# First layer-norm statistics moved from VectorE bn_stats to a centring block in the QKV matmul plus ScalarE squares, with the pipeline schedule shifted to match

A Trainium2 kernel in raw Bass, reviewed for correctness before it was run.

## The reference

~~~python
import numpy as np
import jax
import jax.numpy as jnp
def _softmax(x, axis=-1):
    return jax.nn.softmax(x, axis=axis)
def _gelu(x):
    return jax.nn.gelu(x, approximate=True)
def _silu(x):
    return jax.nn.silu(x)
def _sigmoid(x):
    return jax.nn.sigmoid(x)
def _layernorm(x, axis=-1, eps=1e-05):
    m = jnp.mean(x, axis=axis, keepdims=True)
    v = jnp.var(x, axis=axis, keepdims=True)
    return (x - m) / jnp.sqrt(v + eps)
def _scatter_add(tgt, idx, src, axis=0):
    return tgt.at[idx].add(src)
def _segment_sum(src, seg, n):
    return jax.ops.segment_sum(src, seg, n)
kernel_name = 'mk_seq_preln_d1_jaxref_r8_cb44a8'
def setup_inputs(seed: int=0):
    np.random.seed(seed)
    _w = jnp.asarray
    def _L0_attn_setup():
        import jax, jax.numpy as jnp
        import numpy as np
        FEATS = 128
        HEAD = 16
        HEAD_DIM = FEATS // HEAD
        EPS = 1e-12
        def _l2norm(t):
            n = jnp.sqrt(jnp.sum(t * t, axis=-1, keepdims=True))
            return t / jnp.maximum(n, EPS)
        key = jax.random.key(seed)
        ks = jax.random.split(key, 10)
        s = 0.02
        inp = {'x': jax.random.normal(ks[0], (4, 256, FEATS), dtype=jnp.float32), 'Wq': jax.random.normal(ks[1], (FEATS, FEATS), dtype=jnp.float32) * s, 'bq': jnp.zeros((FEATS,), dtype=jnp.float32), 'Wk': jax.random.normal(ks[2], (FEATS, FEATS), dtype=jnp.float32) * s, 'bk': jnp.zeros((FEATS,), dtype=jnp.float32), 'Wv': jax.random.normal(ks[3], (FEATS, FEATS), dtype=jnp.float32) * s, 'bv': jnp.zeros((FEATS,), dtype=jnp.float32), 'Wo': jax.random.normal(ks[4], (FEATS, FEATS), dtype=jnp.float32) * s, 'bo': jnp.zeros((FEATS,), dtype=jnp.float32), 'm': jnp.full((HEAD,), 0.5, dtype=jnp.float32)}
        return inp
    _L0_attn_in = _L0_attn_setup()
    def _L0_ffn_setup():
        import jax, jax.numpy as jnp
        import numpy as np
        B, S, H = (2, 256, 128)
        N, F, SF, K = (16, 128, 512, 1)
        key = jax.random.key(seed)
        ks = jax.random.split(key, 7)
        std = 0.02
        return {'hidden_states': jax.random.normal(ks[0], (B, S, H), dtype=jnp.float32), 'router_w': jax.random.normal(ks[1], (N, H), dtype=jnp.float32) * std, 'gate_up_proj': jax.random.normal(ks[2], (N, H, 2 * F), dtype=jnp.float32) * std, 'down_proj': jax.random.normal(ks[3], (N, F, H), dtype=jnp.float32) * std, 'shared_gate_w': jax.random.normal(ks[4], (SF, H), dtype=jnp.float32) * std, 'shared_up_w': jax.random.normal(ks[5], (SF, H), dtype=jnp.float32) * std, 'shared_down_w': jax.random.normal(ks[6], (H, SF), dtype=jnp.float32) * std}
    _L0_ffn_in = _L0_ffn_setup()
    _d = {'L0_attn_x': _L0_attn_in['x'], 'L0_attn_Wq': _L0_attn_in['Wq'], 'L0_attn_bq': _L0_attn_in['bq'], 'L0_attn_Wk': _L0_attn_in['Wk'], 'L0_attn_bk': _L0_attn_in['bk'], 'L0_attn_Wv': _L0_attn_in['Wv'], 'L0_attn_bv': _L0_attn_in['bv'], 'L0_attn_Wo': _L0_attn_in['Wo'], 'L0_attn_bo': _L0_attn_in['bo'], 'L0_attn_m': _L0_attn_in['m'], 'L0_ffn_router_w': _L0_ffn_in['router_w'], 'L0_ffn_gate_up_proj': _L0_ffn_in['gate_up_proj'], 'L0_ffn_down_proj': _L0_ffn_in['down_proj'], 'L0_ffn_shared_gate_w': _L0_ffn_in['shared_gate_w'], 'L0_ffn_shared_up_w': _L0_ffn_in['shared_up_w'], 'L0_ffn_shared_down_w': _L0_ffn_in['shared_down_w']}
    _x0 = _d['L0_attn_x']
    _d['L0_attn_x'] = jax.random.normal(jax.random.fold_in(jax.random.key(seed), 1), (4, 1024, 128), dtype=_x0.dtype)
    del _x0
    return _d
def reference(L0_attn_x, L0_attn_Wq, L0_attn_bq, L0_attn_Wk, L0_attn_bk, L0_attn_Wv, L0_attn_bv, L0_attn_Wo, L0_attn_bo, L0_attn_m, L0_ffn_router_w, L0_ffn_gate_up_proj, L0_ffn_down_proj, L0_ffn_shared_gate_w, L0_ffn_shared_up_w, L0_ffn_shared_down_w):
    def _L0_attn_ref(x, Wq, bq, Wk, bk, Wv, bv, Wo, bo, m):
        import jax, jax.numpy as jnp
        import numpy as np
        FEATS = 128
        HEAD = 16
        HEAD_DIM = FEATS // HEAD
        EPS = 1e-12
        def _l2norm(t):
            n = jnp.sqrt(jnp.sum(t * t, axis=-1, keepdims=True))
            return t / jnp.maximum(n, EPS)
        b, n, f = x.shape
        def proj(W, bias):
            y = x @ W + bias
            return y.reshape(b, n, HEAD, HEAD_DIM).transpose(0, 2, 1, 3)
        q = _l2norm(proj(Wq, bq))
        k = _l2norm(proj(Wk, bk))
        v = proj(Wv, bv)
        sim = jnp.einsum('bhid,bhjd->bhij', q, k)
        sigma_m = jax.nn.sigmoid(m).reshape(1, HEAD, 1, 1)
        scaling = jnp.asarray(n, dtype=x.dtype) ** sigma_m
        attn = sim / scaling
        out = jnp.einsum('bhij,bhjd->bhid', attn, v)
        out = out.transpose(0, 2, 1, 3).reshape(b, n, f)
        return out @ Wo + bo
    def _L0_ffn_ref(hidden_states, router_w, gate_up_proj, down_proj, shared_gate_w, shared_up_w, shared_down_w):
        import jax, jax.numpy as jnp
        import numpy as np
        B, S, H = (2, 256, 128)
        N, F, SF, K = (16, 128, 512, 1)
        b, s, h = hidden_states.shape
        hidden = hidden_states.reshape(-1, h)
        t = hidden.shape[0]
        logits = hidden @ router_w.T
        top_vals, top_idx = jax.lax.top_k(logits, K)
        scores = jnp.full_like(logits, -jnp.inf)
        scores = scores.at[jnp.arange(t)[:, None], top_idx].set(top_vals)
        scores = jax.nn.sigmoid(scores.astype(jnp.float32)).astype(hidden.dtype)
        routed_in = hidden[None, :, :] * scores.T[:, :, None]
        gate_up = jnp.einsum('nth,nhf->ntf', routed_in, gate_up_proj)
        gate, up = jnp.split(gate_up, 2, axis=-1)
        routed_out = jnp.einsum('ntf,nfh->nth', up * jax.nn.silu(gate), down_proj)
        expert_sum = routed_out.sum(axis=0)
        shared = jax.nn.silu(hidden @ shared_gate_w.T) * (hidden @ shared_up_w.T) @ shared_down_w.T
        return (shared + expert_sum).reshape(b, s, h)
    x = L0_attn_x
    x = x + _L0_attn_ref(_layernorm(x, axis=-1), L0_attn_Wq, L0_attn_bq, L0_attn_Wk, L0_attn_bk, L0_attn_Wv, L0_attn_bv, L0_attn_Wo, L0_attn_bo, L0_attn_m)
    x = x + _L0_ffn_ref(_layernorm(x, axis=-1), L0_ffn_router_w, L0_ffn_gate_up_proj, L0_ffn_down_proj, L0_ffn_shared_gate_w, L0_ffn_shared_up_w, L0_ffn_shared_down_w)
    return x
_drawn_inputs = setup_inputs
def setup_inputs(seed=0):
    import zlib
    import numpy as np
    out = dict(_drawn_inputs(seed))
    spreads = {'L0_attn_bq': (0.0, 0.392),
     'L0_attn_bk': (0.0, 0.1),
     'L0_attn_bv': (0.0, 0.1),
     'L0_attn_bo': (0.0, 0.1),
     'L0_attn_m': (0.5, 0.6)}
    factors = {'L0_ffn_router_w': 8.0,
     'L0_ffn_gate_up_proj': 8.0,
     'L0_ffn_down_proj': 8.0,
     'L0_ffn_shared_gate_w': 4.85,
     'L0_ffn_shared_up_w': 4.812,
     'L0_ffn_shared_down_w': 4.825}
    for name, (base, spread) in spreads.items():
        noise = np.random.default_rng([zlib.crc32(name.encode()), seed]).standard_normal(out[name].shape)
        drawn = base * np.exp(spread * noise) if base else spread * noise
        out[name] = jnp.asarray(drawn.astype(out[name].dtype))
    for name, factor in factors.items():
        out[name] = (out[name] * factor).astype(out[name].dtype)
    return out
~~~

## The kernel before

This version passed the check below.

Parts that the change does not touch are left out, as marked.

~~~python
from contextlib import ExitStack
import numpy as np
import concourse.bass as bass
from concourse import mybir
ALU = mybir.AluOpType
ACT = mybir.ActivationFunctionType
AX = mybir.AxisListType
F32 = mybir.dt.float32
F32R = mybir.dt.float32r
I32 = mybir.dt.int32
P = 128
def build_block(nc, x, xt, Wq, bq, Wk, bk, Wv, bv, Wo, bo, m, router_t, gate_up, down, gate_t, up_t, down_t, out):
    B, S, D = x.shape
    HEADS = m.shape[0]
    HD = D // HEADS
    E, _, F2 = gate_up.shape
    F = F2 // 2
    SF = gate_t.shape[1]
    T = B * S
    NT = T // P
    TB = S // P
    Q = 4
    NQ = NT // Q
    QB = TB // Q
    KC = SF // P
    NW = NT + E - 1
    NG = -(-NW // Q)
    SPARE = E - 1
    CAP = T + P
    ROW = D + 4
    XRING = 3
    QKV = 3 * D
    QRING = 2
    RING = 3
    YRING = 3
    EPS = 1e-5
    EC = 4
    C1 = 2
    assert D == P and F == P and QB == 2 and NG == 12 and KC == 4
    x_slots = nc.dram_tensor("x_slots", (E * CAP + SPARE * P, ROW), F32, kind="Internal").ap()
    y_slots = nc.dram_tensor("y_slots", (NW * P, D), F32, kind="Internal").ap()
    x_rows = x.rearrange("b (j p) d -> p (b j) d", p=P)
    out_rows = out.rearrange("b (j p) d -> p (b j) d", p=P)
    with ExitStack() as ctx:
        def sb(name, shape, dt=F32):
            return ctx.enter_context(nc.sbuf_tensor(name, shape, dt))
        def sem(name):
            return ctx.enter_context(nc.semaphore(name))
        xres = sb("xres", [P, NT, D])
        h_rows = sb("h_rows", [P, NT, ROW])
        with nc.sbuf_tensor("hT_whole", [P, 2, T], F32) as hT_whole:
            pass
        hT = sb("hT", [P, 2, T], F32R)
        st1 = sb("st1", [P, NT, 6])
        mv1 = sb("mv1", [P, NT, 2])
        rs1 = sb("rs1", [P, NT])
        nm2 = sb("nm2", [P, NT])
        st2 = sb("st2", [P, NT, 6])
        mv2 = sb("mv2", [P, NT, 2])
        rs2 = sb("rs2", [P, NT])
        w_o = sb("w_o", [P, D])
        ident = sb("ident", [P, P])
        before = sb("before", [P, P])
        ones = sb("ones", [P, P])
        before_r = sb("before_r", [P, P], F32R)
        ones_r = sb("ones_r", [P, P], F32R)
        eps_col = sb("eps_col", [P, 1])
        zero_col = sb("zero_col", [P, 1])
        zero_rows = sb("zero_rows", [P, ROW])
        sgT = sb("sgT", [P, 2, SF], F32R)
        suT = sb("suT", [P, 2, SF], F32R)
        sdT = sb("sdT", [P, 2, KC * D], F32R)
        w_gu = sb("w_gu", [P, 2, E, F2], F32R)
# ... lines 74 to 82 left out
        tally = sb("tally", [P, E])
        pos = sb("pos", [P, NT], I32)
        tot_i = sb("tot_i", [P, E], I32)
        count = sb("count", [P, E])
# ... lines 87 to 99 left out
        win = sb("win", [P, 2])
        win_e = sb("win_e", [1, NG * Q], I32)
        win_row = sb("win_row", [1, NG * Q], I32)
        gpos = sb("gpos", [P, NT], I32)
        with ExitStack() as attention:
            def sb_a(name, shape, dt=F32):
                return attention.enter_context(nc.sbuf_tensor(name, shape, dt))
            xT = sb_a("xT", [P, T])
            w_raw = sb_a("w_raw", [P, 2, EC, F2])
            qkv = sb_a("qkv", [P, QRING, Q, QKV])
            sq = sb_a("sq", [P, 2, Q, D])
            qT = sb_a("qT", [P, RING, Q * P])
            ss = sb_a("ss", [P, 2, 2, Q * HEADS])
            rn = sb_a("rn", [P, 2, 2, Q * HEADS])
            vkm = sb_a("vkm", [P, 2, D])
            wb = sb_a("wb", [P, 2, D])
            w_qkv = sb_a("w_qkv", [P, QKV])
            b_qkv = sb_a("b_qkv", [P, QKV])
            center = sb_a("center", [P, P])
            w_c = sb_a("w_c", [P, QKV])
            bo_in = sb_a("bo_in", [2, D])
            bo_hi = sb_a("bo_hi", [2, D], F32R)
            bo_pick = sb_a("bo_pick", [2, 2])
            bo_part = sb_a("bo_part", [2, D])
            bo_r = sb_a("bo_r", [2, Q, D], F32R)
            m_col = sb_a("m_col", [P, 1])
            m_tmp = sb_a("m_tmp", [P, 4])
            head_mask = sb_a("head_mask", [P, D])
            rw_in = sb_a("rw_in", [P, E])
            sg_in = sb_a("sg_in", [P, SF])
            su_in = sb_a("su_in", [P, SF])
            sd_in = sb_a("sd_in", [P, KC, D])
        sg_act = sb("sg_act", [P, 2, 512])
        s_act = sb("s_act", [P, 2, 512])
        s_spl = sb("s_spl", [P, 2, 2, 512], F32R)
        yT = sb("yT", [P, 512])
        move = sb("move", [P, NT, E])
        moved = sb("moved", [P, 3, NT])
        rest = sb("rest", [P, NT])
        xgT = sb("xgT", [P, XRING, 2, Q * P], F32R)
        eg_act = sb("eg_act", [P, 2, Q, F])
# ... lines 141 to 143 left out
        bank = [ctx.enter_context(nc.psum_tensor(f"bank{i}", [P, 512], F32)) for i in range(4)]
        pair = ctx.enter_context(nc.psum_tensor("quad_banks", [P, 4, 512], F32))
        ps_hT, ps_qy, ps_vk, ps_log = bank
        ps_yT, ps_y = bank[2], bank[1]
        ps_gT, ps_aT, ps_yg = bank[3], bank[0], bank[1]
        ld_x = [sem(f"ld_x{c}") for c in range(NQ)]
        ld_xT = [sem(f"ld_xT{c}") for c in range(NQ)]
        ld_we = [sem(f"ld_we{n}") for n in range(E // EC)]
# ... lines 152 to 159 left out
        m_step = sem("m_step")
        var1, std1, rstd1 = sem("var1"), sem("std1"), sem("rstd1")
        center_rdy, wc_mm, wc_rdy, bo_rdy = sem("center_rdy"), sem("wc_mm"), sem("wc_rdy"), sem("bo_rdy")
        qkv_mm, qkv_sb, sq_done, ss_done = sem("qkv_mm"), sem("qkv_sb"), sem("sq_done"), sem("ss_done")
        ssum, nrm, rn_rdy = sem("ssum"), sem("nrm"), sem("rn_rdy")
        v_rdy, q_rdy = sem("v_rdy"), sem("q_rdy")
# ... lines 166 to 186 left out
        block = ctx.enter_context(nc.Block())
        def tiles(c):
            return range(Q * c, Q * c + Q)
        SPLIT_STEPS = (1, 2, 3, 4)
        def live(c):
            return 0 <= c < NQ
        def windows(q):
# ... lines 194 to 196 left out
        def rank_cols(c):
            at = ps_vk[:, 2 * D:] if 4 <= c < NQ - 1 else ps_log[:, 2 * Q * E:]
            return at[:, 0:(1 + Q) * E].rearrange("p (j e) -> p j e", e=E)
        def gate_up_banks(par):
# ... lines 201 to 227 left out
        def _(sp):
            for c in range(NQ):
                sp.dma_start(xT[:, Q * P * c:Q * P * c + Q * P], xt[:, Q * P * c:Q * P * c + Q * P]
                             ).then_inc(ld_xT[c], 16)
                sp.dma_start(xres[:, Q * c:Q * c + Q, :], x_rows[:, Q * c:Q * c + Q, :]).then_inc(ld_x[c], 16)
                if c == 0:
                    for n, b in enumerate((bq, bk, bv)):
# ... lines 235 to 252 left out
            def load_windows(q):
                rows = of_windows(q, win_row, mybir.EngineType.SP, E * CAP + (SPARE - 1) * P)
                for j, n in enumerate(windows(q)):
                    sp.dma_start(h_rows[:, n % NT, :], x_slots[bass.ds(rows[j], P), :]).then_inc(xg_ld[q % NQ], 16)
            sp.wait_ge(win_rdy, 1)
            for landed in scat:
                sp.wait_ge(landed, 16 * NT // 2)
            for q in range(NQ):
                load_windows(q)
# ... lines 262 to 274 left out
        def _(pool):
# ... lines 276 to 306 left out
            g.iota(slot_no[:], pattern=[[0, 1]], base=0, channel_multiplier=1,
                   allow_small_or_imprecise_dtypes=True).then_inc(k_ids, 1)
            def scale_heads(c, col, kind, done):
                pool.wait_ge(rn_rdy, c + 1)
# ... lines 311 to 318 left out
            def split_lo(n):
                e = slice(n * EC, n * EC + EC)
                pool.wait_ge(we_hi, n + 1)
                g.tensor_tensor(w_gu[:, 1, e, :], w_raw[:, n % 2], w_gu[:, 0, e, :].bitcast(F32), ALU.subtract
# ... lines 323 to 327 left out
            def scatter(c, half):
                if half == 0:
                    pool.wait_ge(pos_rdy, c + 1)
                if half == 0 and c == 0:
                    pool.wait_ge(zero_st, 16 * 2)
                for t in tiles(c)[2 * half:2 * half + 2]:
                    if t >= 2:
                        pool.wait_ge(scat[t % 2], 16 * (t // 2))
                    g.indirect_dma_start(out=x_slots, out_offset=bass.IndirectOffsetOnAxis(ap=pos[:, t:t + 1], axis=0),
                                         in_=h_rows[:, t, :], in_offset=None).then_inc(scat[t % 2], 16)
            def scale_rows(q):
                n = windows(q)
                r = q % NQ
                rows = h_rows[:, Q * r:Q * r + len(n), 0:D]
                pool.wait_ge(xg_tanh, q + 1)
                g.tensor_scalar(score[:, r], squash[:, r], 0.5, 0.5, ALU.mult, ALU.add).then_inc(xg_score, 1)
                pool.wait_ge(xg_score, q + 1)
                g.tensor_tensor(rows, rows, score[:, r, 0:len(n)].unsqueeze(2).broadcast_to([P, len(n), D]), ALU.mult
                                ).then_inc(xg_rdy, 1)
            for s in range(NQ):
                if live(s - 5):
                    scatter(s - 5, 0)
                    scatter(s - 5, 1)
# ... lines 351 to 368 left out
            for stored in y_st:
                pool.wait_ge(stored, 16 * NG // YRING)
            for t in range(NT):
                if t >= 2:
                    pool.wait_ge(gath[t % 2], 16 * (t // 2))
                g.indirect_dma_start(out=h_rows[:, t, 0:D], out_offset=None, in_=y_slots,
                                     in_offset=bass.IndirectOffsetOnAxis(ap=gpos[:, t:t + 1], axis=0)
                                     ).then_inc(gath[t % 2], 16)
        @block.scalar
        def _(act):
            a = nc.scalar
            act.dma_start(m_col[:], m.unsqueeze(1).broadcast_to([HEADS, HD])).then_inc(ld_m, 16)
            for dst, src in ((w_qkv[:, 0:D], Wq), (w_qkv[:, D:2 * D], Wk), (w_qkv[:, 2 * D:QKV], Wv)):
                act.dma_start(dst, src).then_inc(ld_wa, 16)
            act.dma_start(bo_in[:], bo.partition_broadcast(2)).then_inc(ld_bo, 16)
            act.wait_ge(ld_m, 16)
            act.wait_ge(k_col, 1)
            a.activation(m_tmp[:, 0:1], m_col[:], ACT.Exp, bias=zero_col[:], scale=-1.0).then_inc(ach, 1)
            act.wait_ge(m_step, 1)
            a.activation(m_tmp[:, 3:4], m_tmp[:, 2:3], ACT.Exp, bias=zero_col[:],
                         scale=-float(np.log(S))).then_inc(ach, 1)
            def std(dst, mv, var, done, c):
                t = slice(Q * c, Q * c + Q)
                act.wait_ge(var, c + 1)
                a.activation(dst[:, t], mv[:, t, 1], ACT.Sqrt, bias=eps_col[:], scale=1.0).then_inc(done, 1)
            def norm_h(c):
                act.wait_ge(rstd2, c + 1)
                for t in tiles(c):
                    last = a.activation(h_rows[:, t, 0:D], xres[:, t, :], ACT.Identity, bias=nm2[:, t:t + 1],
                                        scale=rs2[:, t:t + 1])
                last.then_inc(h_rdy, 1)
            def take_x1(c):
                act.wait_ge(y_mm, c + 1)
                a.copy(xres[:, Q * c:Q * c + Q, :], ps_qy[:].rearrange("p (j d) -> p j d", d=D)).then_inc(x1_rdy, 1)
            def take_hT(c):
                act.wait_ge(hT_mm, c + 1)
                a.copy(hT_raw(c), ps_hT[:]).then_inc(hT_raw_rdy, 1)
            def hT_hi(c):
                act.wait_ge(hT_raw_rdy, c + 1)
                a.copy(hT[:, 0, 512 * c:512 * c + 512], hT_raw(c)).then_inc(hT_hi_rdy, 1)
            def square(c):
                act.wait_ge(qkv_sb, 2 * (c + 1))
                if c >= 1:
                    act.wait_ge(ss_done, c)
                a.activation(sq[:], qkv[:, c % QRING, :, 0:2 * D].rearrange("p j (r d) -> p r j d", r=2), ACT.Square).then_inc(sq_done, 1)
            def head_norms(c):
                act.wait_ge(ssum, c + 1)
                if c >= 2:
                    act.wait_ge(q_rdy, c - 1)
                a.activation(rn[:, c % 2], ss[:, c % 2], ACT.Sqrt).then_inc(nrm, 1)
            def qT_copy(c):
                act.wait_ge(qT_mm, c + 1)
                if c >= RING:
                    act.wait_ge(y_mm, c - RING + 1)
                a.copy(qT[:, c % RING], ps_qy[:]).then_inc(qT_sb, 1)
            def wb_copy(b):
                act.wait_ge(wb_mm, b + 1)
                if b >= 2:
                    act.wait_ge(y_mm, QB * (b - 1))
                a.copy(wb[:, b % 2], ps_vk[:, D:2 * D]).then_inc(wb_rdy, 1)
            def split_hi(n):
                act.wait_ge(ld_we[n], 16)
                a.copy(w_gu[:, 0, n * EC:n * EC + EC, :], w_raw[:, n % 2]).then_inc(we_hi, 1)
            def weights_hi(n):
                act.wait_ge(ld_ws[n], 16)
                w, raw = ((sgT, sg_in[:]), (suT, su_in[:]), (sdT, sd_in[:].rearrange("p k d -> p (k d)")))[n]
                a.copy(w[:, 0], raw).then_inc(ws_hi, 1)
            def silu_shared(c, k):
                act.wait_ge(s_gu_mm, c * KC + k + 1)
                a.activation(sg_act[:, k % 2], pair[:, 2 * (k % 2)], ACT.Silu).then_inc(s_silu, 1)
            def hi_shared(c, k):
                act.wait_ge(s_act_rdy, c * KC + k + 1)
                if c * KC + k >= 2:
                    act.wait_ge(s_dn_mm, c * KC + k - 1)
                a.copy(s_spl[:, k % 2, 0], s_act[:, k % 2]).then_inc(s_hi, 1)
            def yT_copy(c):
                act.wait_ge(s_dn_mm, (c + 1) * KC)
                a.copy(yT[:], ps_yT[:]).then_inc(yT_sb, 1)
            act.wait_ge(wc_mm, 1)
            a.copy(w_c[:], pair[:, 0, 0:QKV]).then_inc(wc_rdy, 1)
            act.wait_ge(k_ones, 1)
            a.copy(ones_r[:], ones[:])
            act.wait_ge(k_pool, 2)
            a.copy(before_r[:], before[:]).then_inc(k_ones, 1)
            std(rs1, mv1, var1, std1, 0)
            std(rs1, mv1, var1, std1, 1)
            for s in range(NQ):
                if 1 <= s < 4:
                    weights_hi(s - 1)
                if s in SPLIT_STEPS:
                    split_hi(SPLIT_STEPS.index(s))
                if live(s - 3):
                    take_x1(s - 3)
                square(s)
                if live(s - 4):
                    take_hT(s - 4)
                if live(s - 3):
                    std(rs2, mv2, var2, std2, s - 3)
                if live(s - 1):
                    qT_copy(s - 1)
                head_norms(s)
                if live(s - 3):
                    norm_h(s - 3)
                if live(s - 4):
                    hT_hi(s - 4)
                if live(s - 1) and (s - 1) % 2:
                    wb_copy((s - 1) // 2)
                if live(s + 2):
                    std(rs1, mv1, var1, std1, s + 2)
            take_x1(5)
            take_hT(4)
            std(rs2, mv2, var2, std2, 5)
            qT_copy(7)
            wb_copy(3)
            norm_h(5)
            take_x1(6)
            take_hT(5)
            std(rs2, mv2, var2, std2, 6)
            norm_h(6)
            take_x1(7)
            take_hT(6)
            std(rs2, mv2, var2, std2, 7)
            norm_h(7)
            act.wait_ge(we_lo, E // EC)
            silu_shared(0, 0)
            take_hT(7)
            silu_shared(0, 1)
# ... lines 496 to 518 left out
            def tanh_rows(q):
# ... lines 520 to 522 left out
                if q >= NQ:
                    act.wait_ge(xg_rdy, q - NQ + 1)
                a.activation(squash[:, r, 0:n], h_rows[:, Q * r:Q * r + n, D], ACT.Tanh, scale=0.5).then_inc(xg_tanh, 1)
            def x_hi(q):
                n = len(windows(q)) * P
                act.wait_ge(gT_mm, q + 1)
                if q >= XRING:
                    act.wait_ge(e_gu_mm, q - XRING + 1)
                a.copy(xgT[:, q % XRING, 0, 0:n], ps_gT[:, 0:n]).then_inc(gT_hi, 1)
            def silu_experts(q):
                n = len(windows(q))
# ... lines 534 to 539 left out
            def take_y(q):
                n = len(windows(q))
                act.wait_ge(e_dn_mm, q + 1)
                if q >= YRING:
                    act.wait_ge(y_st[q % YRING], 16 * (q // YRING))
                a.copy(yg[:, q % YRING, 0:n], ps_yg[:].rearrange("p (j d) -> p j d", d=D)[:, 0:n]).then_inc(yg_rdy, 1)
            def x_hi_and_tanh(q):
                if q == 0:
# ... lines 548 to 558 left out
            over_windows(x_hi_and_tanh, silu_experts, nothing, take_y, lead, lambda k: silu_shared(C1, k))
            shared(C1, NQ)
            end_shared(NQ)
        @block.vector
        def _(dve):
            v = nc.vector
            links = [0]
            def link(ins):
                links[0] += 1
                ins.then_inc(dch, 1)
                dve.wait_ge(dch, links[0])
            def stats(c, st, mv, done):
                for t in tiles(c):
                    last = v.bn_stats(st[:, t, :], xres[:, t, :])
                link(last)
                for t in tiles(c):
                    last = v.bn_aggr(mv[:, t, :], st[:, t, :])
                last.then_inc(done, 1)
            def x_stats(c):
                dve.wait_ge(ld_x[c], 16)
                stats(c, st1, mv1, var1)
            def x_scales(c):
                t = slice(Q * c, Q * c + Q)
                dve.wait_ge(std1, c + 1)
                v.reciprocal(rs1[:, t], rs1[:, t]).then_inc(rstd1, 1)
            def h_scales(c):
                t = slice(Q * c, Q * c + Q)
                dve.wait_ge(std2, c + 1)
                link(v.reciprocal(rs2[:, t], rs2[:, t]))
                v.scalar_tensor_tensor(out=nm2[:, t], in0=mv2[:, t, 0], scalar=-1.0, in1=rs2[:, t], op0=ALU.mult,
                                       op1=ALU.mult).then_inc(rstd2, 1)
            def take_qkv(c):
                if c == 0:
                    dve.wait_ge(ld_b, 16 * 3)
                dve.wait_ge(rstd1, c + 1)
                if c >= QRING:
                    dve.wait_ge(qT_mm, c - QRING + 1)
                    dve.wait_ge(vk_mm, c - QRING + 1)
                for j, t in enumerate(tiles(c)):
                    if j % 2 == 0:
                        dve.wait_ge(qkv_mm, 2 * c + j // 2 + 1)
                    last = v.scalar_tensor_tensor(out=qkv[:, c % QRING, j, :], in0=pair[:, j, 0:QKV],
                                                  scalar=rs1[:, t:t + 1], in1=b_qkv[:], op0=ALU.mult, op1=ALU.add)
                    if j % 2:
                        last.then_inc(qkv_sb, 1)
            def head_sums(c):
                dve.wait_ge(sq_done, c + 1)
                if c >= 2:
                    dve.wait_ge(nrm, c - 1)
                v.tensor_reduce(ss[:, c % 2], sq[:].rearrange("p r j (n d) -> p r (j n) d", d=HD), AX.X, ALU.add
                                ).then_inc(ss_done, 1)
                dve.wait_ge(ss_done, c + 1)
                v.tensor_scalar(ss[:, c % 2], ss[:, c % 2], 1e-24, None, ALU.max).then_inc(ssum, 1)
            def inv_norms(c):
                dve.wait_ge(nrm, c + 1)
# ... lines 614 to 619 left out
            def x1_stats(c):
                dve.wait_ge(x1_rdy, c + 1)
                stats(c, st2, mv2, var2)
            def split_bo():
                dve.wait_ge(ld_bo, 16)
                dve.wait_ge(k_pool, 2)
                link(v.tensor_copy(bo_hi[:], bo_in[:]))
                link(v.tensor_scalar(bo_part[:], bo_in[:], bo_pick[:, 1:2], None, ALU.mult))
                wide = [2, Q, D]
                v.scalar_tensor_tensor(out=bo_r[:], in0=bo_hi[:].bitcast(F32).unsqueeze(1).broadcast_to(wide),
                                       scalar=bo_pick[:, 0:1], in1=bo_part[:].unsqueeze(1).broadcast_to(wide),
                                       op0=ALU.mult, op1=ALU.add).then_inc(bo_rdy, 1)
            def choose(c):
                top = h_rows[:, Q * c:Q * c + Q, D]
# ... lines 634 to 647 left out
                if c + 1 < NQ:
                    dve.wait_ge(hot_rdy, c + 1)
                    link(v.tensor_reduce(tally[:], hot[:, c].bitcast(F32).rearrange("p j e -> p e j"), AX.X, ALU.add))
                    v.tensor_copy(hot[:, c + 1, 0, :], tally[:]).then_inc(tally_rdy, 1)
            def place(c):
                t = slice(Q * c, Q * c + Q)
                rank = rank_cols(c)
                dve.wait_ge(rank_mm, c + 1)
                if c >= 1:
                    dve.wait_ge(pos_rdy, c)
                v.tensor_tensor(here[:], rank[:, 0:Q, :], hot[:, c, 1:1 + Q, :].bitcast(F32), ALU.mult
                                ).then_inc(rank_read, 1)
                dve.wait_ge(rank_read, c + 1)
                v.tensor_reduce(pos[:, t], here[:], AX.X, ALU.max).then_inc(pos_rdy, 1)
            def act_shared(c, k):
                dve.wait_ge(s_silu, c * KC + k + 1)
                if c * KC + k >= 2:
                    dve.wait_ge(s_spl_rdy, c * KC + k - 1)
                v.tensor_tensor(s_act[:, k % 2], pair[:, 2 * (k % 2) + 1], sg_act[:, k % 2], ALU.mult
                                ).then_inc(s_act_rdy, 1)
            def lo_shared(c, k):
                dve.wait_ge(s_hi, c * KC + k + 1)
                v.tensor_tensor(s_spl[:, k % 2, 1], s_act[:, k % 2], s_spl[:, k % 2, 0].bitcast(F32), ALU.subtract
                                ).then_inc(s_spl_rdy, 1)
            dve.wait_ge(k_id, 1)
            v.tensor_scalar(center[:], ident[:], -1.0 / D, None, ALU.add).then_inc(center_rdy, 1)
            x_stats(0)
            dve.wait_ge(ach, 1)
            link(v.tensor_scalar(m_tmp[:, 1:2], m_tmp[:, 0:1], 1.0, None, ALU.add))
            v.reciprocal(m_tmp[:, 2:3], m_tmp[:, 1:2]).then_inc(m_step, 1)
            split_bo()
            x_stats(1)
            x_scales(0)
            for s in range(NQ):
                take_qkv(s)
                if s == 0:
                    dve.wait_ge(ach, 2)
                    dve.wait_ge(k_pool, 2)
                    link(v.tensor_scalar(head_mask[:], head_mask[:], m_tmp[:, 3:4], None, ALU.mult))
                if live(s - 3):
                    x1_stats(s - 3)
                head_sums(s)
                if live(s - 3):
                    h_scales(s - 3)
                if live(s - 1) and (s - 1) % 2:
                    mask_vk((s - 1) // 2)
                if live(s - 4):
                    choose(s - 4)
                inv_norms(s)
                if live(s + 1):
                    x_scales(s + 1)
                if live(s + 2):
                    x_stats(s + 2)
                if live(s - 4):
                    place(s - 4)
            x1_stats(5)
            mask_vk(3)
            h_scales(5)
            choose(4)
            place(4)
            x1_stats(6)
            h_scales(6)
            choose(5)
            x1_stats(7)
            h_scales(7)
            place(5)
            choose(6)
            place(6)
            choose(7)
            act_shared(0, 0)
            place(7)
            act_shared(0, 1)
            total = rank_cols(NQ - 1)[:, Q, :]
            link(v.scalar_tensor_tensor(out=tot_i[:], in0=total, scalar=float(P - 1), in1=base[:], op0=ALU.add,
                                        op1=ALU.subtract))
            v.engine_nop().then_inc(rank_read, 1)
            link(v.tensor_scalar(til_i[:], tot_i[:], P.bit_length() - 1, None, ALU.logical_shift_right))
            link(v.tensor_copy(til[:], til_i[:]))
            v.tensor_scalar(count[:], tot_i[:], -float(P - 1), None, ALU.add)
            link(v.tensor_tensor_scan(til_end[:], ones[:, 0:E], til[:], 0.0, ALU.mult, ALU.add))
            v.tensor_tensor(first[:], til_end[:], til[:], ALU.subtract)
            v.tensor_scalar(jump[:], til[:], -float(P), float(CAP), ALU.mult, ALU.add)
            v.scalar_tensor_tensor(out=slack[:], in0=til[:], scalar=-float(P), in1=count[:], op0=ALU.mult, op1=ALU.add)
            link(v.tensor_scalar(past[:], til_end[:], slot_no[:], None, ALU.is_le))
            v.tensor_reduce(past_n[:], past[:], AX.X, ALU.add)
            link(v.scalar_tensor_tensor(out=inner[:], in0=first[:], scalar=slot_no[:], in1=past[:], op0=ALU.is_lt,
                                        op1=ALU.subtract))
            v.tensor_scalar(win[:, 0:1], past_n[:], float(E - 1), float(D), ALU.min, ALU.mult)
            v.tensor_tensor(past[:], past[:], jump[:], ALU.mult)
            link(v.tensor_tensor(inner[:], inner[:], slack[:], ALU.mult))
            v.tensor_reduce(past_jump[:], past[:], AX.X, ALU.add)
            link(v.tensor_reduce(extra[:], inner[:], AX.X, ALU.add))
            link(v.scalar_tensor_tensor(out=past_jump[:], in0=slot_no[:], scalar=float(P), in1=past_jump[:], op0=ALU.mult,
                                        op1=ALU.add))
            v.tensor_tensor(win[:, 1:2], past_jump[:], extra[:], ALU.add).then_inc(win_set, 1)
            lo_shared(0, 0)
            dve.wait_ge(win_mm, 1)
# ... lines 745 to 750 left out
            def add_experts(c):
# ... lines 752 to 754 left out
                r = xres[:, Q * c:Q * c + Q, :]
                v.tensor_tensor(r, r, h_rows[:, Q * c:Q * c + Q, 0:D], ALU.add).then_inc(fin, 1)
            def add_shared(c):
                dve.wait_ge(yT_mm, c + 1)
                r = xres[:, Q * c:Q * c + Q, :]
                v.tensor_tensor(r, ps_y[:].rearrange("p (j d) -> p j d", d=D), r, ALU.add).then_inc(y_free, 1)
            def shared(lo, hi):
                if lo > 0:
# ... lines 763 to 804 left out
            def return_rows():
                link(v.scalar_tensor_tensor(out=shift[:], in0=first[:], scalar=float(P), in1=base[:], op0=ALU.mult,
                                            op1=ALU.subtract))
                for n, per_expert in enumerate((shift, base, slack)):
                    for c in range(NQ):
                        last = v.tensor_tensor(move[:, Q * c:Q * c + Q, :], hot[:, c, 1:1 + Q, :].bitcast(F32),
                                               per_expert[:].unsqueeze(1).broadcast_to([P, Q, E]), ALU.mult)
                    link(last)
                    link(v.tensor_reduce(moved[:, n], move[:], AX.X, ALU.add))
                link(v.tensor_tensor(rest[:], pos[:], moved[:, 1], ALU.subtract))
                link(v.scalar_tensor_tensor(out=rest[:], in0=rest[:], scalar=float(P), in1=moved[:, 2], op0=ALU.is_ge,
                                            op1=ALU.mult))
                link(v.tensor_tensor(rest[:], moved[:, 0], rest[:], ALU.subtract))
                v.tensor_tensor(gpos[:], pos[:], rest[:], ALU.add).then_inc(gpos_rdy, 1)
            def nothing(q):
                pass
            def lead(k):
                if k == 2:
                    add_shared(C1 - 1)
            shared(0, C1)
            lo_shared(C1 - 1, KC - 1)
            over_windows(x_lo, act_experts, copy_actT, nothing, lead, lambda k: act_shared(C1, k))
            shared(C1, NQ)
            end_shared(NQ)
            for c in range(NQ - C1 - 2, NQ):
                add_experts(c)
        @block.tensor
        def _(pe):
            te = nc.tensor
            def center_weights():
                pe.wait_ge(center_rdy, 1)
                pe.wait_ge(ld_wa, 16 * 3)
                te.matmul(pair[:, 0, 0:QKV], center[:], w_qkv[:], start=True, stop=True).then_inc(wc_mm, 1)
            def turn_h(c):
                pe.wait_ge(h_rdy, c + 1)
                if c >= 1:
                    pe.wait_ge(hT_raw_rdy, c)
                for j, t in enumerate(tiles(c)):
                    last = te.transpose(ps_hT[:, P * j:P * j + P], h_rows[:, t, 0:D], ident[:])
                last.then_inc(hT_mm, 1)
            def project(c):
                if c == 0:
                    pe.wait_ge(wc_rdy, 1)
                pe.wait_ge(ld_xT[c], 16)
                for j in range(Q):
                    if j % 2 == 0 and c >= 1:
                        pe.wait_ge(qkv_sb, 2 * (c - 1) + j // 2 + 1)
                    at = Q * P * c + P * j
                    last = te.matmul(pair[:, j, 0:QKV], xT[:, at:at + P], w_c[:], start=True, stop=True)
                    if j % 2:
                        last.then_inc(qkv_mm, 1)
            def v_by_k(c):
                b, h = divmod(c, QB)
                if h == 0 and b >= 1:
                    pe.wait_ge(wb_rdy, b)
                pe.wait_ge(v_rdy, c + 1)
                for j in range(Q):
                    last = te.matmul(ps_vk[:, 0:D], qkv[:, c % QRING, j, 2 * D:QKV], qkv[:, c % QRING, j, D:2 * D],
                                     start=(h == 0 and j == 0), stop=(h == QB - 1 and j == Q - 1))
                last.then_inc(vk_mm, 1)
            def fold_wo(b):
                if b == 0:
                    pe.wait_ge(ld_wo, 16)
                pe.wait_ge(vkm_rdy, b + 1)
                te.matmul(ps_vk[:, D:2 * D], vkm[:, b % 2], w_o[:], start=True, stop=True).then_inc(wb_mm, 1)
            def turn_q(c):
                pe.wait_ge(q_rdy, c + 1)
# ... lines 872 to 875 left out
                for j in range(Q):
                    last = te.transpose(ps_qy[:, P * j:P * j + P], qkv[:, c % QRING, j, 0:D], ident[:])
                last.then_inc(qT_mm, 1)
            def attend(c):
# ... lines 880 to 883 left out
                if c == 0:
                    pe.wait_ge(bo_rdy, 1)
                    pe.wait_ge(k_ones, 2)
                pe.wait_ge(ld_x[c], 16)
                te.matmul(ps_qy[:], ones_r[0:2, :], bo_r[:].rearrange("p j d -> p (j d)"), start=True, stop=False)
                for j in range(Q):
                    te.matmul(ps_qy[:, P * j:P * j + P], qT[:, c % RING, P * j:P * j + P], wb[:, c // QB % 2],
                              start=False, stop=False)
                te.matmul(ps_qy[:], ident[:], xres[:, Q * c:Q * c + Q, :].rearrange("p j d -> p (j d)"),
                          start=False, stop=True).then_inc(y_mm, 1)
            def split_product(out, lhs, rhs):
                te.matmul(out, lhs[:, 0], rhs[:, 0], start=True, stop=False)
                te.matmul(out, lhs[:, 0], rhs[:, 1], start=False, stop=False)
                return te.matmul(out, lhs[:, 1], rhs[:, 0], start=False, stop=True)
            def route(c):
                pe.wait_ge(hT_raw_rdy, c + 1)
# ... lines 900 to 905 left out
                for j in range(Q):
                    at = Q * E * (c % 2) + E * j
                    last = te.matmul(ps_log[:, at:at + E], hT_raw(c)[:, P * j:P * j + P], rw_in[:],
                                     start=True, stop=True)
                last.then_inc(log_mm, 1)
            def rank_tokens(c):
# ... lines 912 to 920 left out
                mine = hot[:, c]
                te.matmul(rank[:], ones_r[:], mine, start=True, stop=False)
                te.matmul(rank[:, 0:Q, :], before_r[:], mine[:, 1:1 + Q, :], start=False, stop=False)
                for s in range(1, Q + 1):
                    last = te.matmul(rank[:, s:1 + Q, :], ones_r[:], mine[:, 0:1 + Q - s, :], start=False, stop=(s == Q))
                last.then_inc(rank_mm, 1)
            def gate_up_shared(c, k):
# ... lines 928 to 933 left out
                split_product(pair[:, 2 * (k % 2)], sgT[:, :, P * k:P * k + P], h)
                split_product(pair[:, 2 * (k % 2) + 1], suT[:, :, P * k:P * k + P], h).then_inc(s_gu_mm, 1)
            def down_shared(c, k):
                pe.wait_ge(s_spl_rdy, c * KC + k + 1)
# ... lines 938 to 941 left out
                te.matmul(ps_yT[:], w[:, 1], h[:, 0], start=False, stop=False)
                te.matmul(ps_yT[:], w[:, 0], h[:, 1], start=False, stop=(k == KC - 1)).then_inc(s_dn_mm, 1)
            center_weights()
            pe.wait_ge(k_id, 1)
# ... lines 946 to 1077 left out
_INS = ["L0_attn_x", "L0_attn_Wq", "L0_attn_bq", "L0_attn_Wk", "L0_attn_bk", "L0_attn_Wv", "L0_attn_bv", "L0_attn_Wo",
        "L0_attn_bo", "L0_attn_m", "L0_ffn_router_w", "L0_ffn_gate_up_proj", "L0_ffn_down_proj",
        "L0_ffn_shared_gate_w", "L0_ffn_shared_up_w", "L0_ffn_shared_down_w"]
_TURNED = ("L0_ffn_router_w", "L0_ffn_shared_gate_w", "L0_ffn_shared_up_w", "L0_ffn_shared_down_w")
def kernel(**inputs):
# ... lines 1083 to 1091 left out
    args = [nc.dram_tensor(name, a.shape, F32, kind="ExternalInput").ap() for name, a in arrays.items()]
    out = nc.dram_tensor("out", arrays["L0_attn_x"].shape, F32, kind="ExternalOutput").ap()
# ... lines 1094 to 1096 left out
~~~

## The change

The change takes the first layer norm's statistics off VectorE. The centring matrix I − 1/D becomes the last 128 columns of `w_c`, so each projection matmul fills a whole PSUM bank with QKV and the centred rows. ScalarE squares the centred rows with an accumulated sum, then takes the square root with scale 1/D and eps as bias. VectorE keeps only the reciprocal, and `x_std` now runs one chunk ahead of its use instead of two.

~~~diff
--- before.py
+++ after.py
@@ -50,10 +50,9 @@
         h_rows = sb("h_rows", [P, NT, ROW])
         with nc.sbuf_tensor("hT_whole", [P, 2, T], F32) as hT_whole:
             pass
         hT = sb("hT", [P, 2, T], F32R)
-        st1 = sb("st1", [P, NT, 6])
-        mv1 = sb("mv1", [P, NT, 2])
+        sum_sq = sb("sum_sq", [P, NT])
         rs1 = sb("rs1", [P, NT])
         nm2 = sb("nm2", [P, NT])
         st2 = sb("st2", [P, NT, 6])
         mv2 = sb("mv2", [P, NT, 2])
@@ -114,10 +113,10 @@
             vkm = sb_a("vkm", [P, 2, D])
             wb = sb_a("wb", [P, 2, D])
             w_qkv = sb_a("w_qkv", [P, QKV])
             b_qkv = sb_a("b_qkv", [P, QKV])
-            center = sb_a("center", [P, P])
-            w_c = sb_a("w_c", [P, QKV])
+            w_c = sb_a("w_c", [P, QKV + D])
+            away = sb_a("away", [P, D])
             bo_in = sb_a("bo_in", [2, D])
             bo_hi = sb_a("bo_hi", [2, D], F32R)
             bo_pick = sb_a("bo_pick", [2, 2])
             bo_part = sb_a("bo_part", [2, D])
@@ -390,8 +389,17 @@
             def std(dst, mv, var, done, c):
                 t = slice(Q * c, Q * c + Q)
                 act.wait_ge(var, c + 1)
                 a.activation(dst[:, t], mv[:, t, 1], ACT.Sqrt, bias=eps_col[:], scale=1.0).then_inc(done, 1)
+            def x_std(c):
+                for j, t in enumerate(tiles(c)):
+                    if j % 2 == 0:
+                        act.wait_ge(qkv_mm, 2 * c + j // 2 + 1)
+                    last = a.activation(away[:], pair[:, j, QKV:], ACT.Square, accum_out=sum_sq[:, t:t + 1])
+                last.then_inc(var1, 1)
+                t = slice(Q * c, Q * c + Q)
+                act.wait_ge(var1, c + 1)
+                a.activation(rs1[:, t], sum_sq[:, t], ACT.Sqrt, bias=eps_col[:], scale=1.0 / D).then_inc(std1, 1)
             def norm_h(c):
                 act.wait_ge(rstd2, c + 1)
                 for t in tiles(c):
                     last = a.activation(h_rows[:, t, 0:D], xres[:, t, :], ACT.Identity, bias=nm2[:, t:t + 1],
@@ -444,15 +452,14 @@
             def yT_copy(c):
                 act.wait_ge(s_dn_mm, (c + 1) * KC)
                 a.copy(yT[:], ps_yT[:]).then_inc(yT_sb, 1)
             act.wait_ge(wc_mm, 1)
-            a.copy(w_c[:], pair[:, 0, 0:QKV]).then_inc(wc_rdy, 1)
+            a.copy(w_c[:, 0:QKV], pair[:, 0, 0:QKV]).then_inc(wc_rdy, 1)
             act.wait_ge(k_ones, 1)
             a.copy(ones_r[:], ones[:])
             act.wait_ge(k_pool, 2)
             a.copy(before_r[:], before[:]).then_inc(k_ones, 1)
-            std(rs1, mv1, var1, std1, 0)
-            std(rs1, mv1, var1, std1, 1)
+            x_std(0)
             for s in range(NQ):
                 if 1 <= s < 4:
                     weights_hi(s - 1)
                 if s in SPLIT_STEPS:
@@ -472,10 +479,10 @@
                 if live(s - 4):
                     hT_hi(s - 4)
                 if live(s - 1) and (s - 1) % 2:
                     wb_copy((s - 1) // 2)
-                if live(s + 2):
-                    std(rs1, mv1, var1, std1, s + 2)
+                if live(s + 1):
+                    x_std(s + 1)
             take_x1(5)
             take_hT(4)
             std(rs2, mv2, var2, std2, 5)
             qT_copy(7)
@@ -573,11 +580,8 @@
                 link(last)
                 for t in tiles(c):
                     last = v.bn_aggr(mv[:, t, :], st[:, t, :])
                 last.then_inc(done, 1)
-            def x_stats(c):
-                dve.wait_ge(ld_x[c], 16)
-                stats(c, st1, mv1, var1)
             def x_scales(c):
                 t = slice(Q * c, Q * c + Q)
                 dve.wait_ge(std1, c + 1)
                 v.reciprocal(rs1[:, t], rs1[:, t]).then_inc(rstd1, 1)
@@ -669,17 +673,15 @@
                 dve.wait_ge(s_hi, c * KC + k + 1)
                 v.tensor_tensor(s_spl[:, k % 2, 1], s_act[:, k % 2], s_spl[:, k % 2, 0].bitcast(F32), ALU.subtract
                                 ).then_inc(s_spl_rdy, 1)
             dve.wait_ge(k_id, 1)
-            v.tensor_scalar(center[:], ident[:], -1.0 / D, None, ALU.add).then_inc(center_rdy, 1)
-            x_stats(0)
+            v.tensor_scalar(w_c[:, QKV:], ident[:], -1.0 / D, None, ALU.add).then_inc(center_rdy, 1)
             dve.wait_ge(ach, 1)
             link(v.tensor_scalar(m_tmp[:, 1:2], m_tmp[:, 0:1], 1.0, None, ALU.add))
             v.reciprocal(m_tmp[:, 2:3], m_tmp[:, 1:2]).then_inc(m_step, 1)
             split_bo()
-            x_stats(1)
-            x_scales(0)
             for s in range(NQ):
+                x_scales(s)
                 take_qkv(s)
                 if s == 0:
                     dve.wait_ge(ach, 2)
                     dve.wait_ge(k_pool, 2)
@@ -693,12 +695,8 @@
                     mask_vk((s - 1) // 2)
                 if live(s - 4):
                     choose(s - 4)
                 inv_norms(s)
-                if live(s + 1):
-                    x_scales(s + 1)
-                if live(s + 2):
-                    x_stats(s + 2)
                 if live(s - 4):
                     place(s - 4)
             x1_stats(5)
             mask_vk(3)
@@ -833,9 +831,9 @@
             te = nc.tensor
             def center_weights():
                 pe.wait_ge(center_rdy, 1)
                 pe.wait_ge(ld_wa, 16 * 3)
-                te.matmul(pair[:, 0, 0:QKV], center[:], w_qkv[:], start=True, stop=True).then_inc(wc_mm, 1)
+                te.matmul(pair[:, 0, 0:QKV], w_c[:, QKV:], w_qkv[:], start=True, stop=True).then_inc(wc_mm, 1)
             def turn_h(c):
                 pe.wait_ge(h_rdy, c + 1)
                 if c >= 1:
                     pe.wait_ge(hT_raw_rdy, c)
@@ -849,9 +847,9 @@
                 for j in range(Q):
                     if j % 2 == 0 and c >= 1:
                         pe.wait_ge(qkv_sb, 2 * (c - 1) + j // 2 + 1)
                     at = Q * P * c + P * j
-                    last = te.matmul(pair[:, j, 0:QKV], xT[:, at:at + P], w_c[:], start=True, stop=True)
+                    last = te.matmul(pair[:, j], xT[:, at:at + P], w_c[:], start=True, stop=True)
                     if j % 2:
                         last.then_inc(qkv_mm, 1)
             def v_by_k(c):
                 b, h = divmod(c, QB)
~~~

## The check

The check is the build for the chip, then a run in the instruction-level simulator with its race detector on. The run must end, and the outputs must be finite and agree with the reference within bounds. The ways it can end:

A. it passes
B. a data race: two accesses to the same memory (SBUF, PSUM or DRAM) that nothing orders, a PSUM bank conflict among them
C. a semaphore race: a wait that different increments can meet, or an increment or clear that is not ordered with a wait and can change what the wait sees
D. deadlock or hang: instructions wait on each other for ever, whether the build finds the cycle, the simulator stops, or the run times out
E. NaN or inf turns up in an output or on the way
F. wrong values: finite, but they differ from the reference by more than the check allows
G. a read of memory that was never written or still holds another tile's data, or an access out of bounds
H. the build refuses the kernel: no space, an operand or instruction that the hardware rules do not allow, or a check of the builder such as low-precision accumulation
I. the chip stops the program with an error

## The review, before the run

**Arithmetic and shapes.** `w_c[:, QKV:]` holds I − 1/D, which is symmetric. As the stationary operand it still gives C·W, and as moving columns it gives x − mean. QKV + D = 384 + 128 = 512 fp32, exactly one bank, so `te.matmul(pair[:, j], ..., w_c[:])` is legal. `scale=1.0 / D` with `bias=eps_col` gives sqrt(var + eps), as the reference does. Squaring centred values avoids cancellation, so the error stays at fp32 rounding level. Safe.

**`w_c`.** VectorE writes columns 384:512 and PE waits for `center_rdy`. ScalarE writes columns 0:384 after `wc_mm`, and `project(0)` waits for `wc_rdy`. The two writes are disjoint and both are ordered before PE's full read.

**PSUM `pair`.** ScalarE reads bank j after `qkv_mm >= 2c + j//2 + 1`; PE increments it on j = 1 and j = 3, so the counts match.
- VectorE reads the same banks only after `rstd1`, which follows `std1`, which follows `var1` on the fourth square. ScalarE and VectorE therefore never share a bank at once.
- PE overwrites bank j for chunk c+1 after `qkv_sb`, which follows VectorE and so also ScalarE.
- While ScalarE reads banks 0 and 1, PE may write banks 2 and 3, which are other banks.

**Semaphore counts.** `x_std` runs for chunk 0 before the loop and for 1 to 7 in steps 0 to 6. That gives eight increments each of `var1` and `std1`. `x_scales(s)` runs eight times and waits for `std1 >= s + 1`. Each of these semaphores has one producing engine.

**`sum_sq` and `rs1`.** The four accumulator columns are distinct. `act.wait_ge(var1, c + 1)` separates them from the square root on the same engine. The accumulator output yields the row sum, so no prior memset is needed.

**`xres`.** VectorE no longer waits for `ld_x[c]`. The remaining uses go through PE's `pe.wait_ge(ld_x[c], 16)` in `attend`, then `y_mm`, `take_x1` and `x1_rdy`. The order is transitive.

**Deadlock.** ScalarE now stops at the end of step s until `project(s+1)` has run. Its own waits are for the load `ld_xT[s+1]`, which SP issues without a wait, and for `qkv_sb` of chunk s, which `square(s)` had already required.
- The new cycle would need PE to wait, ahead of `project(s+1)`, for something ScalarE does in step s+1 before `square(s+1)`. The candidates are `take_x1(s-2)`, `weights_hi` and `split_hi`.
- The only plausible PE consumer is `turn_q(s)`, which reuses `ps_qy`. It also needs `q_rdy` from the end of step s, and its copy comes after `square(s+1)`, so `project(s+1)` should stand first on PE. The PE loop itself is not shown.
- On VectorE, `place` now precedes `x_scales`. It already preceded `take_qkv`, so no new cycle arises there.

**Space.** The resident part shrinks by 1024 − 128 bytes per partition. The attention scope grows by 512. Later buffers that reuse this space are written only after work that follows the last projection.

**Least trusted place: `away`.** Every square in `x_std` writes the same 128 columns: four writes per chunk with no semaphore between one ScalarE write and the next. `qkv_mm` does not order ScalarE against itself. Nothing reads `away`, so only write-after-write is at stake.

The Trainium skill's PSUM page calls the ScalarE queue strict FIFO, and its VectorE page reports the same-engine hazard as read-after-write. PE already writes the same bank repeatedly without waits in `attend`. Between chunks, the `var1` wait orders the writes.

Against that, the older code takes explicit same-engine waits for write-after-read, as with `here` in `place` and `s_act` in `act_shared`. A detector that demands a semaphore for every same-engine pair would report `away`. In-order writes from one engine most likely count as ordered.

Chances: A 63%, B 23%, C 1%, D 5%, E 1%, F 2%, G 2%, H 2%, I 1%.

Forecast: A

## The result

The version failed with a data race.

~~~text
RaceCondition: Single-core race (core 0)
WRITE(away) without proper synchronization with prior op WRITE(away) which is Activation instruction #11, but this WRITE is only synchronized with Activation instructions through #8.
Prior Instruction I-909 : ACT Activation wait:S[qkv_mm]>=1 out=[dt.float32@away_set:[[128, 128], [1, 128]], dt.float32@sum_sq_set:[[32, 128], [1, 1]]] in=[dt.float32@quad_banks_set+384:[[2048, 128], [1, 128]], 0, 1, 0] func=ActivationFunctionType.Square 
Current Instruction I-910 : ACT Activation out=[dt.float32@away_set:[[128, 128], [1, 128]], dt.float32@sum_sq_set+1:[[32, 128], [1, 1]]] in=[dt.float32@quad_banks_set+896:[[2048, 128], [1, 128]], 0, 1, 0] func=ActivationFunctionType.Square 
~~~

## The repair

A later version passed the same check. Against the failing version:

~~~diff
--- before.py
+++ after.py
@@ -109,19 +109,19 @@
             sq = sb_a("sq", [P, 2, Q, D])
             qT = sb_a("qT", [P, RING, Q * P])
             ss = sb_a("ss", [P, 2, 2, Q * HEADS])
             rn = sb_a("rn", [P, 2, 2, Q * HEADS])
             vkm = sb_a("vkm", [P, 2, D])
             wb = sb_a("wb", [P, 2, D])
             w_qkv = sb_a("w_qkv", [P, QKV])
             b_qkv = sb_a("b_qkv", [P, QKV])
             w_c = sb_a("w_c", [P, QKV + D])
-            away = sb_a("away", [P, D])
+            away = sb_a("away", [P, Q, D])
             bo_in = sb_a("bo_in", [2, D])
             bo_hi = sb_a("bo_hi", [2, D], F32R)
             bo_pick = sb_a("bo_pick", [2, 2])
             bo_part = sb_a("bo_part", [2, D])
             bo_r = sb_a("bo_r", [2, Q, D], F32R)
             m_col = sb_a("m_col", [P, 1])
             m_tmp = sb_a("m_tmp", [P, 4])
             head_mask = sb_a("head_mask", [P, D])
             rw_in = sb_a("rw_in", [P, E])
@@ -388,19 +388,19 @@
                          scale=-float(np.log(S))).then_inc(ach, 1)
             def std(dst, mv, var, done, c):
                 t = slice(Q * c, Q * c + Q)
                 act.wait_ge(var, c + 1)
                 a.activation(dst[:, t], mv[:, t, 1], ACT.Sqrt, bias=eps_col[:], scale=1.0).then_inc(done, 1)
             def x_std(c):
                 for j, t in enumerate(tiles(c)):
                     if j % 2 == 0:
                         act.wait_ge(qkv_mm, 2 * c + j // 2 + 1)
-                    last = a.activation(away[:], pair[:, j, QKV:], ACT.Square, accum_out=sum_sq[:, t:t + 1])
+                    last = a.activation(away[:, j], pair[:, j, QKV:], ACT.Square, accum_out=sum_sq[:, t:t + 1])
                 last.then_inc(var1, 1)
                 t = slice(Q * c, Q * c + Q)
                 act.wait_ge(var1, c + 1)
                 a.activation(rs1[:, t], sum_sq[:, t], ACT.Sqrt, bias=eps_col[:], scale=1.0 / D).then_inc(std1, 1)
             def norm_h(c):
                 act.wait_ge(rstd2, c + 1)
                 for t in tiles(c):
                     last = a.activation(h_rows[:, t, 0:D], xres[:, t, :], ACT.Identity, bias=nm2[:, t:t + 1],
                                         scale=rs2[:, t:t + 1])
~~~

## Which parts matter

Each of these was run through the same check:

- only the part of the repair at lines 118 to 118 (from `away = sb_a("away", [P, D])`) of the failing version: was refused by the build ("AssertionError: activation free size mismatch: AP[0] has 512 elements per partition, AP[1] has 128 elements per partition /   line 1092, in kernel: build_block(nc, *args, out) /   line 376, in build_block: @block.scalar")
- only the part of the repair at lines 397 to 397 (from `last = a.activation(away[:], pair[:, j, QKV:], ACT.Square, accum_out=s`) of the failing version: was refused by the build ("AssertionError: activation free size mismatch: AP[0] has 1 elements per partition, AP[1] has 128 elements per partition /   line 1092, in kernel: build_block(nc, *args, out) /   line 376, in build_block: @block.scalar")

## Why

**The fault.** `x_std` sends every square of a chunk to the same scratch: `last = a.activation(away[:], pair[:, j, QKV:], ACT.Square, accum_out=sum_sq[:, t:t + 1])`. `away` is `[P, D]`, so all four squares write the same 128 columns. Only the fourth carries an increment, `last.then_inc(var1, 1)`, and the wait on it comes after the loop. The only wait inside the loop is on `qkv_mm`, which PE increments.

**Which pair the tool names.** The two instructions read `quad_banks_set+384` and `+896`, which are columns `QKV:` of banks 0 and 1. They accumulate into `sum_sq_set` and `sum_sq_set+1`. These are j = 0 and j = 1 of `x_std(0)`, called before the loop. The first has `wait:S[qkv_mm]>=1`. The second has no wait, because `j % 2 == 0` is false.

**The numbers #11 and #8.** Counting the printed ScalarE block with its DMA issues:
- `m_col`, three weight loads and `bo_in` are 1 to 5.
- The two `ACT.Exp` activations are 6 and 7.
- The `w_c` copy is 8, and the `ones_r` and `before_r` copies are 9 and 10.
- The first square is 11.

The count agrees with the message. ScalarE knows of #8 through PE: the copy increments `wc_rdy`, `project(0)` waits for it, and its matmuls then raise `qkv_mm` to 1. No wait that ScalarE has passed reports #9 to #11. The second square therefore writes `away` with no proof that #11 has finished. Program order on ScalarE was not accepted as that proof.

**How far it extends.** The tool stopped at the first pair. By the code, j = 1 and j = 2 are also unordered. The wait at j = 2 is for PE, whose matmuls into banks 2 and 3 depend, from chunk 1 on, on `qkv_sb` of the previous chunk, and in no chunk on this chunk's squares. From j = 2 to j = 3 there is no wait. That makes three neighbouring pairs per chunk and 24 over eight chunks, besides the pairs further apart; those beyond the first were not reported.

**The repair.** `away = sb_a("away", [P, Q, D])` gives four blocks of 128 columns, and `away[:, j]` sends each square to its own. The four writes in a chunk no longer overlap. The next chunk reuses the blocks only after `act.wait_ge(var1, c + 1)`, met by the fourth square. The repaired version passed, so the checker takes the wait on the fourth as covering the three before it.

Both lines are needed, as the runs of parts show. With only the larger buffer, the build refused 512 output elements against 128 input elements. With only the new index on the old buffer, `away[:, j]` is one column, and the build refused 1 against 128. Neither part run reached the race detector.

The repair removes the overlap; it does not hide it. The cost is `away` growing from 512 to 2048 bytes per partition.

The matmul widening, the centring columns of `w_c`, the accumulator column per tile and the new VectorE order were left unchanged and passed.

**Not settled.** Keeping one `away` with a semaphore increment and wait after every square should also give the order, but it was not run.

## On a chip

Probably only the checker objects. The code never reads `away` and the sums go to separate `sum_sq` columns, so the order in which the discarded squares land cannot change a result. The Trainium skill's PSUM page calls the ScalarE queue strict FIFO, but nothing shown measures two ScalarE writes to one SBUF address.

## The review in hindsight

The review found the cause and chose the wrong letter. It named `away` as the least trusted place, noted that no semaphore stands between one ScalarE write and the next, and gave B 23%.

The step that failed was "In-order writes from one engine most likely count as ordered." It rested on the FIFO queue and on PE writing one bank repeatedly in `attend`. Queue order alone says in what order instructions start, not that the earlier one has finished. The PE comparison does not carry over: the PSUM page states that matmuls start and complete in program order, and for ScalarE it states only the queue.

The code held better evidence. VectorE's `link` increments a semaphore and waits on it on the same engine. `here` and `s_act`, which the review itself cited, wait before being rewritten. Runs of instructions without waits, such as `st[:, t, :]` in `stats`, `h_rows[:, t, 0:D]` in `norm_h` and the slices of `move`, write a different slice each time. In the printed code `away` was the exception to that habit.

The other conclusions hold: the arithmetic, the PSUM order, the counts, and the `var1` wait ordering `away` between chunks.

## What to carry to other kernels

When an instruction is used only for its accumulator output, its main output is still a write, and a scratch shared by several such instructions needs an order or separate slots. This race detector did not accept ScalarE's program order as that order. Check each unwaited run on one engine for overlapping outputs, and trace whether any wait inside it leads back to that engine's previous write. For a wait on another engine's progress, ask whether that progress depended on the earlier write.
